# A change to a kernel

A Trainium2 kernel in raw Bass. Each change is traced through the code before it is run; then its result is given, and at the end why.

## The inputs

The reference program's inputs, by name, type and shape:

~~~text
L0_attn_x: float32 [8, 512, 128]
L0_attn_ln_g: float32 [128]
L0_attn_ln_b: float32 [128]
L0_attn_w_xproj: float32 [128, 192]
L0_attn_w_dt: float32 [64, 128]
L0_attn_b_dt: float32 [128]
L0_attn_A_log: float32 [128, 64]
L0_attn_D_ssm: float32 [128]
L0_attn_w_ssm_out: float32 [128, 128]
L0_attn_wq: float32 [128, 128]
L0_attn_wk: float32 [128, 32]
L0_attn_wv: float32 [128, 32]
L0_attn_wo: float32 [128, 128]
L0_attn_rel_bias: float32 [65, 16]
L0_attn_w_wm: float32 [128, 128]
L0_attn_b_wm: float32 [128]
L0_attn_episodic: float32 [1, 512, 16]
L0_attn_w_dc1: float32 [16, 64]
L0_attn_b_dc1: float32 [64]
L0_attn_w_dc2: float32 [64, 128]
L0_attn_b_dc2: float32 [128]
L0_attn_w_imp: float32 [128, 1]
L0_attn_b_imp: float32 [1]
L0_attn_w_conv: float32 [128, 4]
L0_attn_b_conv: float32 [128]
L0_ffn_kernel: float32 [128, 128]
L0_ffn_bias: float32 [128]
L0_ffn_a: float32 [128, 16]
L0_ffn_b: float32 [16, 128]
~~~

## The kernel

This version passes the check below. Parts that the changes do not touch are left out, as marked.

~~~python
from contextlib import ExitStack
import concourse.bass as bass
from concourse import mybir
F32 = mybir.dt.float32
BF16 = mybir.dt.bfloat16
ALU = mybir.AluOpType
ACT = mybir.ActivationFunctionType
AX = mybir.AxisListType
NB = 8
L = 512
D = 128
NT = L // 128
H, KVH, HD = 16, 4, 8
REP = H // KVH
W = 32
NBLK = L // W
HALO = W
LP = L + 2 * HALO
NS = 64
DTR = 64
# ... lines 21 to 24 left out
EPS = 1e-5
MASKED = -1.0e9
BIG = 3.0e38
UNITS = D // 2
GROUPS = UNITS // 4
RW_ATTN, RW_SSM, RW_CONV, RW_MEM, MEM_MIX = 0.2, 0.45, 0.15, 0.2, 0.3
ROUND = 12582912.0
RELPAD = 160
PRE = {n: i for i, n in enumerate(["xaT", "xnT", "dti", "dtpre", "B", "C", "q", "k", "v"])}
MEM = {n: i for i, n in enumerate(["es0", "conv", "es1", "pt0", "es2", "pt1", "es3", "pt2", "pt3"])}
TAIL = {n: i for i, n in enumerate(["proj", "back", "zT", "ffn"])}
N_PRE, N_MEM, N_TAIL = len(PRE), len(MEM), len(TAIL)
JOB_AT = {12: ("t", "back"), 14: ("p", "xaT"), 16: ("p", "xnT"), 18: ("t", "zT"), 20: ("t", "ffn"),
          22: ("p", "dti"), 24: ("p", "dtpre"), 26: ("p", "B"), 28: ("p", "C"), 30: ("m", "es0"),
          36: ("m", "conv"), 38: ("m", "es1"), 41: ("m", "pt0"), 43: ("m", "es2"), 46: ("m", "pt1"),
# ... lines 40 to 45 stand in the diff
      "ln_stats": 3, "ln_aggr": 4, "ln_root": 4, "ln_apply": 11, "scale_xn": 13,
      "softplus_logs": 25, "rounding": 26, "log1p": 26, "dt": 28, "u": 29, "high": 34,
      "r0": 33, "r1": 34, "mid": 39, "lo0": 39, "lo1": 40, "tanh": 37, "gate": 40}
# ... lines 49 to 58 left out
LN = {n: i + 1 for i, n in enumerate(
    ["stats", "aggr", "ve", "r", "vr", "vrr", "ve2", "r2", "xa", "xn"])}
N_LN = len(LN)
SP = {n: i + 1 for i, n in enumerate(
    ["abs", "relu", "exp", "ln", "sum", "lost", "log1p", "dt", "u", "hi0", "hi1", "r0", "r1", "mid0",
     "mid1", "lo0", "lo1"])}
N_SP = len(SP)
# ... lines 66 to 70 left out
N_PROJ = 3 + 4 + REP
N_Q_DMA = KVH * REP
N_V_DMA = 12
def hybrid_block_kernel(nc, x, ln_g, ln_b, w_xproj, w_dt, b_dt, A_log, D_ssm, w_ssm_out, wq, wk, wv,
# ... lines 75 to 77 left out
    with ctx:
        def sb(name, shape, dt=F32):
            return ctx.enter_context(nc.sbuf_tensor(name, shape, dt))
        def sem(name):
            return ctx.enter_context(nc.semaphore(name))
        bank = [ctx.enter_context(nc.psum_tensor(f"bank{i}", [128, 512], F32)) for i in range(8)]
        dtP, uP, yP, sP, ptP, jobP = bank[0:2], bank[2:4], bank[4], bank[5], bank[6], bank[7]
        ident = sb("ident", [128, 128])
        sel_bc = sb("sel_bc", [96, GROUPS, 2, NS], BF16)
        sel_red = sb("sel_red", [128, GROUPS, 32])
        mhalf = sb("mhalf", [128, NT])
        eps_t = sb("eps_t", [128, NT])
        w_dti = sb("w_dti", [D, DTR])
        w_B2 = sb("w_B2", [D, 2, NS])
        w_C2 = sb("w_C2", [D, 2, NS])
        w_dt_s = sb("w_dt_s", [DTR, D])
        wq_s = sb("wq_s", [D, H * HD])
        wv_raw = sb("wv_raw", [D, KVH, HD])
        wk_raw = sb("wk_raw", [D, KVH, HD])
        wk_p = sb("wk_p", [D, KVH, 32])
        wv_p = sb("wv_p", [D, KVH, 32])
        wo_p = sb("wo_p", [128, REP, D])
# ... lines 100 to 105 left out
        g_col, b_col, bdt_col, bconv_col, bwm_col, bdc2_col, dssm_col = (cols[:, i:i + 1] for i in range(7))
# ... lines 107 to 123 left out
        ones_row = sb("ones_row", [1, 128])
# ... lines 125 to 137 left out
        xa = sb("xa", [128, NT, D])
        xn = sb("xn", [128, NT, D])
        xaT = [sb(f"xaT{p}", [D, LP]) for p in range(2)]
        xnT = sb("xnT", [D, L])
        B2 = [sb(f"B2_{p}", [128, L]) for p in range(2)]
        C2 = [sb(f"C2_{p}", [128, L]) for p in range(2)]
        sp_e, sp_r = (t[:, :, :].rearrange("p t d -> p (t d)") for t in (xn, xa))
        sp_l = sb("sp_l", [D, L])
        sp_t = sb("sp_t", [D, L])
        uv = sb("uv", [D, L])
        dti, dtv, res = sp_l[0:DTR, :], sp_t, (sp_e, sp_r)
        parts = [sb(f"parts{i}", [D, 3, L], BF16) for i in range(2)]
        spread = [[sb(f"spread{i}_{p}", [96, 4, L], BF16) for p in range(2)] for i in range(2)]
        qn = sb("qn", [H * HD, L])
        v_tok = sb("v_tok", [128, NT, KVH * 32])
        q4 = sb("q4", [128, NBLK, REP, W])
        k4 = sb("k4", [128, KVH, LP])
        vw = sb("vw", [3 * W, NBLK, KVH, 32])
        dA = sb("dA", [128, 4, L])
        dbx = sb("dbx", [128, 2, L])
        hst = sb("hst", [128, 4, L])
        prod = sb("prod", [128, 8, L])
        yT = sb("yT", [D, L])
# ... lines 161 to 166 left out
        ao4 = sb("ao4", [128, REP, L])
# ... lines 168 to 171 left out
        mprobT = sb("mprobT", [128, 4, L])
        epiT, hidT, decT = mprobT[0:CD, 0, :], mprobT[0:64, 1, :], mprobT[:, 2, :]
        cv_v = sb("cv_v", [D, L])
        cv_a = sb("cv_a", [D, L])
        cs = sb("cs", [D, L])
        fT = sb("fT", [D, L])
# ... lines 178 to 186 left out
        w_first, w_in = sem("w_first"), sem("w_in")
# ... lines 188 to 191 left out
        pool_zeros = sem("pool_zeros")
        w_padded = sem("w_padded")
        w_scaled = sem("w_scaled")
        const_ready = sem("const_ready")
# ... lines 196 to 203 left out
        done = {f: sem(f"{f}_job_done") for f in "pmt"}
        ln_step, sp_step, cv_step, l2_step = sem("ln_step"), sem("sp_step"), sem("cv_step"), sem("l2_step")
        parts_in, q_in, v_in = sem("parts_in"), sem("q_in"), sem("v_in")
# ... lines 207 to 209 left out
        INDEX = {"p": PRE, "m": MEM, "t": TAIL}
        def wait(eng, s, value):
            if isinstance(value, int) and value <= 0:
                return
# ... lines 214 to 219 stand in the diff
            front(0, 0)
            body(0, 0)
            with eng.Fori(0, (NB - 2) // 2) as k:
# ... lines 223 to 228 left out
        def last(B):
            return isinstance(B, int) and B == NB - 1
        INIT = {n: i + 1 for i, n in enumerate(
            ["A_t", "A_e", "A_n", "rel_t", "rel_c",
             "epi_t", "epi_c", "hid", "gelu", "dec", "dec_c", "dec_s", "dec_t", "dec_m",
# ... lines 234 to 239 stand in the diff
            def column(v):
                return v.rearrange("(p a) -> p a", a=1)
            def x_load(b):
                sp.dma_start(x_sb[:, b, :, :], x[b].rearrange("(t p) d -> p t d", p=128)) \
# ... lines 244 to 246 left out
            for dst, src in ((g_col, column(ln_g)), (b_col, column(ln_b)), (w_dti[:, :], w_xproj[:, 0:DTR]),
                             (w_dt_s[:, :], w_dt), (bdt_col, column(b_dt)),
                             (w_B2[:, 0, :], w_xproj[:, DTR:DTR + NS]), (w_B2[:, 1, :], w_xproj[:, DTR:DTR + NS]),
                             (w_C2[:, 0, :], w_xproj[:, DTR + NS:]), (w_C2[:, 1, :], w_xproj[:, DTR + NS:]),
                             (wq_s[:, :], wq), (wk_raw[:, :, :].rearrange("d a b -> d (a b)"), wk),
                             (wv_raw[:, :, :].rearrange("d a b -> d (a b)"), wv)):
                sp.dma_start(dst, src).then_inc(w_first, 16)
                n += 1
                if n == 2:
                    for j in range(2):
                        sp.dma_start(alog2[:, j, :], A_log).then_inc(a_in, 16)
            assert n == N_FIRST_DMA
            sp.dma_start(rel_raw[:, :], rel_bias).then_inc(a_in, 16)
            x_load(1)
            n = 0
            for dst, src in ((bconv_col, column(b_conv)), (bwm_col, column(b_wm)), (bdc2_col, column(b_dc2)),
                             (dssm_col, column(D_ssm)), (wconv_s[:, :], w_conv),
                             (epi[:, :, :], episodic[0].rearrange("(c p) k -> p c k", p=128)),
                             (w_dc1_s[:, :], w_dc1), (bdc1_col[:, :], column(b_dc1)), (w_dc2_s[:, :], w_dc2),
                             (wf[:, :], ffn_w), (fa[:, :], ffn_a), (fb[:, :], ffn_b),
                             (bias_row[:, :], ffn_bias.rearrange("(a n) -> a n", a=1)),
# ... lines 268 to 274 stand in the diff
                    .then_inc(w_in, 16)
                n += 1
            assert n == N_W_DMA
            sp.wait_ge(init, INIT["rel_c"])
            sp.dma_start(rel_dram, relpad[:, :].unsqueeze(1).to_broadcast([H, W, RELPAD])).then_inc(rel_out, 16)
            sp.wait_ge(rel_out, 16)
            flat = rel_dram.rearrange("h q k -> (h q k)")
            for v in range(3):
                for r in range(REP):
                    src = bass.AP(flat.tensor, flat.offset + r * W * RELPAD + W,
                                  [[RELPAD - 1, W], [REP * W * RELPAD, KVH], [1, 3 * W]])
                    sp.dma_start(bias3[r * W:(r + 1) * W, v, :, :], src).then_inc(bias_in, 16)
            def body(B, p):
# ... lines 288 to 292 left out
                if not last(B):
                    front(B + 1, 1 - p)
            def front(B, p):
                wait(sp, u_ready, (B - 1) * UNITS)
                wait(sp, dt_ready, (B - 1) * UNITS)
                for part, made in enumerate(("hi", "mid", "lo")):
                    for i in range(2):
                        wait(sp, sp_step, B * N_SP + SP[f"{made}{i}"])
                        for c in range(4):
                            sp.dma_start(spread[i][p][32 * part:32 * part + 32, c, :],
                                         parts[i][32 * c:32 * c + 32, part, :]).then_inc(parts_in, 16)
                wait(sp, done["p"], job_count("p", B, "q"))
                for g in range(KVH):
                    for r in range(REP):
                        h = g * REP + r
                        sp.dma_start(q4[32 * g:32 * g + HD, :, r, :],
                                     qn[h * HD:(h + 1) * HD, :].rearrange("p (n q) -> p n q", q=W)).then_inc(q_in, 16)
                wait(sp, done["p"], job_count("p", B, "v"))
                for j in range(3):
                    for m in range(4):
                        blocks = [n for n in range(NBLK) if 0 <= n - 1 + j < NBLK and (n - 1 + j) % 4 == m]
                        t0 = (blocks[0] - 1 + j) // 4
                        sp.dma_start(vw[32 * j:32 * j + 32, blocks[0]:blocks[-1] + 1:4, :, :]
                                     .rearrange("p n g h -> p n (g h)"),
                                     v_tok[32 * m:32 * m + 32, t0:t0 + len(blocks), :]).then_inc(v_in, 16)
            def store(B, p):
                wait(sp, out_ready, B + 1)
                dst = out[B] if isinstance(B, int) else out[bass.ds(B, 1)].rearrange("a l d -> (a l) d")
                sp.dma_start(dst.rearrange("(t p) d -> p t d", p=128), outb[:, :, :]).then_inc(out_done, 16)
            run_batches(sp, front, body, store)
            sp.wait_ge(out_done, 16 * NB)
        @block.scalar
        def _(act):
# ... lines 326 to 328 left out
                                           jobP[64 * j:64 * j + 64, 0:D].rearrange("p (g j) -> p g j", j=2)[:, :, j],
                                           ACT.Exp)
            ins.then_inc(init, 1)
# ... lines 332 to 338 stand in the diff
                if s == 0:
                    act.wait_ge(w_in, 16 * N_W_DMA)
                    act.wait_ge(init, INIT["epi_t"])
                    nc.scalar.activation(epiT, jobP[0:CD, :], ACT.Copy).then_inc(init, 1)
                if s == 2:
                    act.wait_ge(init, INIT["hid"])
                    nc.scalar.activation(hidT, jobP[0:64, :], ACT.Gelu, bias=bdc1_col[:, :]).then_inc(init, 1)
                if s == 4:
                    act.wait_ge(init, INIT["dec"])
                    nc.scalar.activation(decT, jobP[:, :], ACT.Identity, bias=bdc2_col).then_inc(init, 1)
                    act.wait_ge(init, INIT["dec_c"])
                    nc.scalar.activation(decTs[:, :], decT, ACT.Copy, scale=float(D) ** -0.5).then_inc(init, 1)
                if s == 6:
                    act.wait_ge(init, INIT["dec_t"])
                    nc.scalar.activation(dec_m[:, :, :].rearrange("p c d -> p (c d)"), jobP[:, :], ACT.Copy,
                                         scale=RW_MEM * MEM_MIX).then_inc(init, 1)
                    nc.scalar.activation(wf_abs[:, :], wf[:, :], ACT.Abs).then_inc(init, 1)
                if s == 10:
                    act.wait_ge(init, INIT["w_bc"])
                    nc.scalar.activation(wsc[:, 0:1], jobP[:, 0:1], ACT.Copy).then_inc(init, 1)
                if s == 12:
                    act.wait_ge(init, INIT["fa_t"])
                    nc.scalar.activation(faT[:, :], jobP[0:RANK, 0:D], ACT.Copy).then_inc(init, 1)
            def scale_xn(B):
                wait(act, ln_step, B * N_LN + LN["xa"])
# ... lines 364 to 395 stand in the diff
                act.wait_ge(sp_step, B * N_SP + SP["exp"])
                nc.scalar.activation(sp_l[:, :], sp_e[:, :], ACT.Ln, bias=1.0).then_inc(sp_step, 1)
                nc.scalar.activation(sp_t[:, :], sp_e[:, :], ACT.Copy, bias=1.0).then_inc(sp_step, 1)
            def high_parts(B):
                wait(act, parts_in, B * 16 * N_PARTS_DMA)
                wait(act, sp_step, B * N_SP + SP["u"])
                for i, v in enumerate((dtv, uv)):
                    nc.scalar.activation(parts[i][:, 0, :], v[:, :], ACT.Copy).then_inc(sp_step, 1)
            def mid_parts(B):
                wait(act, sp_step, B * N_SP + SP["r1"])
                for i in range(2):
                    nc.scalar.activation(parts[i][:, 1, :], res[i][:, :], ACT.Copy).then_inc(sp_step, 1)
            def front(B, p):
                scale_xn(B)
                for name in PRE:
                    if name == "B":
                        softplus_logs(B)
                    if name == "q":
# ... lines 414 to 420 stand in the diff
                i, q = divmod(s, 4)
                wait(act, dt_ready, B * UNITS + s + 1)
                wait(act, scan_done, B * UNITS + s - 3)
                g = GROUPS * q + i
                nc.scalar.activation(dA[:, s % 4, :], dtP[s % 2][:, :], ACT.Exp, scale=A_rep[:, g:g + 1]) \
                    .then_inc(exp_done, 1)
            def y_copy(B):
                wait(act, red_done, (B + 1) * GROUPS)
                wait(act, ready["t"], B * N_TAIL)
                nc.scalar.activation(yT[:, :], yP[:, :], ACT.Copy).then_inc(y_evac, 1)
            def probabilities(B, k, half):
# ... lines 432 to 434 left out
                for g in (2 * half, 2 * half + 1):
                    ins = nc.scalar.activation(prob[:, k % 4, g, :], s_sb[:, k % 2, g, :], ACT.Exp,
                                               bias=nmax[:, k % 2, g:g + 1], scale=-1.0, accum_out=psum_r[:, k % 4, g:g + 1])
                if half == 1:
                    ins.then_inc(p_exp, 1)
            def probT_copy(B, k):
                wait(act, pt_ready, B * NBLK + k + 1)
                wait(act, pv_ready, B * NBLK + k)
                nc.scalar.activation(probT[:, :, :].rearrange("p g t -> p (g t)"), ptP[0:3 * W, :], ACT.Copy) \
                    .then_inc(pt_evac, 1)
            def ao_copy(B, k):
# ... lines 446 to 448 left out
                nc.scalar.activation(ao4[:, :, k * W:(k + 1) * W],
                                     ptP[:, 0:128].rearrange("p (r q) -> p r q", r=REP), ACT.Copy).then_inc(ao_evac, 1)
            def mem_exp(B, t):
# ... lines 452 to 454 left out
                ins = nc.scalar.activation(mprob[:, t % 2, :], jobP[:, :], ACT.Exp, bias=mmx[:, t:t + 1],
# ... lines 456 to 458 left out
                act.sem_inc(done["m"], 1)
            def memT_copy(B, t):
# ... lines 461 to 463 left out
                nc.scalar.activation(mprobT[:, :, t * 128:(t + 1) * 128],
                                     jobP[:, :].rearrange("p (c t) -> p c t", c=4), ACT.Copy).then_inc(done["m"], 1)
            def conv_bias(B):
                wait_job(act, "m", B, "conv")
                nc.scalar.activation(cv_v[:, :], jobP[:, :], ACT.Identity, bias=bconv_col).then_inc(cv_step, 1)
                act.wait_ge(cv_step, B * N_CV + CV["v"])
                act.sem_inc(done["m"], 1)
            def conv_tanh(B):
                nc.scalar.activation(cv_a[:, :], cv_v[:, :], ACT.Tanh, scale=0.5).then_inc(cv_step, 1)
            def proj_copy(B):
                wait_job(act, "t", B, "proj")
                nc.scalar.activation(fT[:, :], jobP[:, :], ACT.Identity, bias=bwm_s[:, :]).then_inc(done["t"], 1)
            def zT_copy(B):
                wait_job(act, "t", B, "zT")
                nc.scalar.activation(zT[:, :], jobP[:, :], ACT.Copy).then_inc(done["t"], 1)
            def empty_job(fam, name, B, p):
                if fam == "p":
                    if not last(B):
                        pre_job(name, B + 1, 1 - p)
                elif name == "zT":
                    if not first(B):
                        zT_copy(B - 1)
                elif name == "conv":
                    conv_bias(B)
                elif name[:2] == "pt":
                    memT_copy(B, int(name[2]))
            def body(B, p):
                for s in range(UNITS):
                    if s + AHEAD < UNITS:
                        unit_exp(B, s + AHEAD)
                    elif not last(B):
# ... lines 495 to 519 left out
                    if not last(B):
# ... lines 521 to 530 left out
                proj_copy(B)
                zT_copy(B)
            run_batches(act, front, body, tail)
# ... lines 534 to 552 stand in the diff
                    wait(pe, done["p"], job_count("p", 0, "v"))
                    transposes([epi[:, c, :] for c in range(4)], CD, 128).then_inc(init, 1)
                if s == 2:
                    pe.wait_ge(init, INIT["epi_c"])
                    mm(jobP[0:64, :], w_dc1_s[:, :], epiT, start=True, stop=True).then_inc(init, 1)
                if s == 4:
                    pe.wait_ge(init, INIT["gelu"])
                    mm(jobP[:, :], w_dc2_s[:, :], hidT, start=True, stop=True).then_inc(init, 1)
# ... lines 561 to 563 left out
                if s == 8:
                    pe.wait_ge(init, INIT["w_max"])
                    nc.tensor.transpose(jobP[0:1, 0:D], wmax[:, :], ident[:, :]).then_inc(init, 1)
                if s == 10:
                    pe.wait_ge(init, INIT["w_max1"])
                    mm(jobP[:, 0:1], ones_row[:, :], wmax1[:, :], start=True, stop=True).then_inc(init, 1)
                if s == 12:
                    pe.wait_ge(init, INIT["w_q3"])
                    nc.tensor.transpose(jobP[0:RANK, 0:D], fa[:, :], ident[:, :]).then_inc(init, 1)
                if s == 13:
                    pe.wait_ge(init, INIT["fa_c"])
                    mm(jobP[:, 0:D], faT[:, :], fb[:, :], start=True, stop=True).then_inc(init, 1)
# ... lines 576 to 579 left out
            def fill(fam, B, name):
                if before[0] is not None:
                    f, b, n = before[0]
                    wait(pe, done[f], job_count(f, b, n))
# ... lines 584 to 615 stand in the diff
                wait(pe, dbx_done, B * UNITS + s - 1)
                mm(uP[s % 2][:, :], sel_bc[:, i, :, :].rearrange("k j n -> k (j n)"), spread[1][p][:, q, :],
                   start=True, stop=True).then_inc(u_ready, 1)
            def unit_dt(B, p, s):
                i, q = divmod(s, 4)
                if s == 0:
                    wait(pe, parts_in, (B + 1) * 16 * N_PARTS_DMA)
                wait(pe, exp_done, B * UNITS + s - 1)
                mm(dtP[s % 2][:, :], sel_bc[:, i, :, :].rearrange("k j n -> k (j n)"), spread[0][p][:, q, :],
# ... lines 625 to 631 stand in the diff
            def y_start(B, p):
                if first(B):
                    pe.wait_ge(w_scaled, 1)
                wait(pe, y_evac, B)
                mm(yP[:, :], ddiag[:, :], xaT[p][:, HALO:HALO + L], start=True, stop=False,
                   skip_group_check=True).then_inc(y_started, 1)
            def reduce_group(B, i):
                wait(pe, prod_done, B * UNITS + 4 * i + 4)
                for q in range(4):
                    ins = mm(yP[32 * q:32 * q + 32, :], sel_red[:, i, :], prod[:, (i % 2) * 4 + q, :], start=False,
                             stop=(i == GROUPS - 1), skip_group_check=True)
                ins.then_inc(red_done, 1)
            def scores(B, p, k):
                if k == 0:
                    wait(pe, done["p"], job_count("p", B, "k"))
                    wait(pe, q_in, (B + 1) * 16 * N_Q_DMA)
                wait(pe, s_max, B * NBLK + k)
                mm(sP[:, 0:KVH * 3 * W], q4[:, k, :, :].rearrange("p r q -> p (r q)"), k4[:, :, k * W:k * W + 3 * W],
                   start=True, stop=True).then_inc(s_ready, 1)
            def prob_transposes(B, k):
                wait(pe, p_norm, B * NBLK + k + 1)
                wait(pe, ao_evac, B * NBLK + k)
                for g in range(KVH):
                    ins = nc.tensor.transpose(ptP[0:3 * W, g * 128:(g + 1) * 128], prob[:, k % 4, g, :], ident[:, :])
                ins.then_inc(pt_ready, 1)
            def values(B, p, k):
# ... lines 658 to 660 left out
                for g in range(KVH):
                    ins = mm(ptP[32 * g:32 * g + 32, 0:128], vw[:, k, g, :], probT[:, g, :], start=True, stop=True)
                ins.then_inc(pv_ready, 1)
            def conv_tap(B, p, tap):
                if tap == 0:
                    fill("m", B, "conv")
                o = HALO - (TAPS - 1) + tap
                ins = mm(jobP[:, :], convdiag[:, tap, :], xaT[p][:, o:o + L], start=(tap == 0), stop=(tap == TAPS - 1))
                if tap == TAPS - 1:
                    filled(ins, "m", B, "conv")
            def mem_job(name, B, p):
                fill("m", B, name)
                if name[:2] == "es":
                    t = int(name[2])
                    ins = mm(jobP[:, :], xaT[p][:, HALO + t * 128:HALO + (t + 1) * 128], decTs[:, :], start=True,
# ... lines 676 to 681 left out
            def project(B, p, n):
                if n == 0:
                    fill("t", B, "proj")
                    ins = mm(jobP[:, :], w_x[:, :], xaT[p][:, HALO:HALO + L], start=True, stop=False)
                elif n == 1:
                    wait(pe, cv_step, (B + 1) * N_CV)
                    ins = mm(jobP[:, :], cs_id[:, :], cs[:, :], start=False, stop=False)
                elif n < 6:
                    wait(pe, done["m"], job_count("m", B, "pt3"))
                    ins = mm(jobP[:, :], dec_m[:, n - 2, :], mprobT[:, n - 2, :], start=False, stop=False)
                elif n < 10:
                    wait(pe, ao_evac, (B + 1) * NBLK)
                    ins = mm(jobP[:, :], wo_p[:, n - 6, :], ao4[:, n - 6, :], start=False, stop=False)
                else:
                    wait(pe, y_evac, B + 1)
                    ins = mm(jobP[:, :], w_ssm[:, :], yT[:, :], start=False, stop=True)
                    filled(ins, "t", B, "proj")
            def tail_job(name, B, p):
                fill("t", B, name)
                if name == "back":
                    wait(pe, done["t"], job_count("t", B, "proj"))
                    ins = transposes([fT[:, t * 128:(t + 1) * 128] for t in range(NT)], 128, 128)
                elif name == "zT":
                    wait(pe, l2_step, B * N_L2 + L2["z"])
                    ins = transposes([z[:, t, :] for t in range(NT)], 128, 128)
                else:
                    wait(pe, done["t"], job_count("t", B, "zT"))
                    for t in range(NT):
                        mm(jobP[:, t * D:(t + 1) * D], zT[:, t * 128:(t + 1) * 128], W2[:, :], start=True,
                           stop=False)
                        ins = mm(jobP[:, t * D:(t + 1) * D], ones_row[:, :], bias_row[:, :], start=False, stop=True)
                filled(ins, "t", B, name)
            def body(B, p):
                before[0] = ("p", B, "v")
                for s in range(UNITS):
                    if s < UNITS - 1:
                        unit_u(B, p, s + 1)
                    elif not last(B):
# ... lines 720 to 722 left out
                    elif not last(B):
# ... lines 724 to 726 left out
                    else:
                        if s == AT["reduce"]:
                            reduce_group(B - 1, GROUPS - 1)
                        if 0 <= s - AT["project"] < N_PROJ:
                            project(B - 1, 1 - p, s - AT["project"])
# ... lines 732 to 744 left out
                    tap = s - JOB_SLOT["conv"] + TAPS - 1
# ... lines 746 to 748 left out
                    if fam == "t" and not first(B):
                        tail_job(name, B - 1, 1 - p)
                    if fam == "p" and not last(B):
# ... lines 752 to 759 stand in the diff
                for name in ("back", "zT", "ffn"):
                    tail_job(name, B, p)
            run_batches(pe, front, body, tail)
# ... lines 763 to 772 stand in the diff
                    v.memset(bias3[:, 0, :, 0:W], -MASKED)
                    v.memset(bias3[:, 2, :, 2 * W:3 * W], -MASKED).then_inc(bias_done, 1)
                    dve.wait_ge(bias_done, 1)
                if s == 2:
                    dve.wait_ge(w_in, 16 * N_W_DMA)
                    v.tensor_scalar(wo_p[:, :, :], wo_p[:, :, :], RW_ATTN, None, ALU.mult)
                    v.tensor_scalar(w_ssm[:, :], w_ssm[:, :], RW_SSM, None, ALU.mult)
                    v.scalar_tensor_tensor(w_x[:, :], w_x[:, :], RW_MEM, ident[:, :], ALU.mult, ALU.add)
                    v.tensor_scalar(cs_id[:, :], ident[:, :], 0.5 * RW_CONV, None, ALU.mult)
                    v.tensor_scalar(bwm_s[:, :], bwm_col, RW_MEM, None, ALU.mult)
                    v.tensor_scalar(ddiag[:, :], ident[:, :], dssm_col, None, ALU.mult).then_inc(w_scaled, 1)
                    for k in range(TAPS):
                        ins = v.tensor_scalar(convdiag[:, k, :], ident[:, :], wconv_s[:, k:k + 1], None, ALU.mult)
# ... lines 786 to 792 left out
                if s == 10:
# ... lines 794 to 796 left out
                    v.tensor_scalar(wsc[:, 1:2], wsc[:, 3:4], 7.0, None, ALU.mult)
                    v.tensor_scalar(wsc[:, 2:3], wsc[:, 0:1], 1.0 / 7.0, None, ALU.mult).then_inc(init, 1)
                    dve.wait_ge(init, INIT["w_s"])
                    v.tensor_scalar(wf_abs[:, :], wf[:, :], wsc[:, 1:2], ROUND, ALU.mult, ALU.add).then_inc(init, 1)
                    dve.wait_ge(init, INIT["w_q1"])
                    v.tensor_scalar(wf_abs[:, :], wf_abs[:, :], ROUND, 7.0, ALU.subtract, ALU.min).then_inc(init, 1)
                    dve.wait_ge(init, INIT["w_q2"])
                    v.tensor_scalar(wf_abs[:, :], wf_abs[:, :], -8.0, wsc[:, 2:3], ALU.max, ALU.mult).then_inc(init, 1)
                if s == 13:
                    dve.wait_ge(init, INIT["ab"])
                    v.tensor_tensor(W2[:, :], wf_abs[:, :], jobP[:, 0:D], ALU.add).then_inc(init, 1)
# ... lines 808 to 816 left out
            def ln_aggr(B):
# ... lines 818 to 821 left out
                v.tensor_scalar(ve[:, :], mv[:, :, 1], EPS, None, ALU.add).then_inc(ln_step, 1)
# ... lines 823 to 826 left out
            def ln_apply(B):
                dve.wait_ge(ln_step, B * N_LN + LN["r2"])
                for t in range(NT):
                    ins = v.tensor_scalar(xa[:, t, :], xin(B)[:, t, :], mv[:, t, 0:1], rr[:, t:t + 1], ALU.subtract,
                                          ALU.mult)
                ins.then_inc(ln_step, 1)
            def softplus_rounding(B):
                dve.wait_ge(sp_step, B * N_SP + SP["sum"])
                v.scalar_tensor_tensor(sp_t[:, :], sp_t[:, :], 1.0, sp_e[:, :], ALU.subtract, ALU.subtract) \
                    .then_inc(sp_step, 1)
            def front(B, p):
                ln_stats(B)
# ... lines 839 to 845 stand in the diff
                wait(dve, u_ready, B * UNITS + s + 1)
                wait(dve, scan_done, B * UNITS + s - 1)
                v.tensor_tensor(dbx[:, s % 2, :], uP[s % 2][:, :], B2[p][:, :], ALU.mult).then_inc(dbx_done, 1)
            def unit_scan(B, s):
# ... lines 850 to 852 left out
                v.tensor_tensor_scan(hst[:, s % 4, :], dA[:, s % 4, :], dbx[:, s % 2, :], 0.0, ALU.mult,
                                     ALU.add).then_inc(scan_done, 1)
# ... lines 855 to 857 left out
            def bias_and_max(B, k):
                row = 0 if k == 0 else 2 if k == NBLK - 1 else 1
                for g in range(KVH):
                    ins = v.tensor_tensor_reduce(s_sb[:, k % 2, g, :], sP[:, g * 3 * W:(g + 1) * 3 * W],
                                                 bias3[:, row, g, :], 1.0, BIG, ALU.add, ALU.min,
# ... lines 863 to 871 left out
            def mem_norm(B, t):
# ... lines 873 to 875 left out
                v.tensor_scalar(mprob[:, t % 2, :], mprob[:, t % 2, :], minv[:, t:t + 1], None, ALU.mult) \
                    .then_inc(m_norm, 1)
            def conv_gate(B):
                wait(dve, cv_step, B * N_CV + CV["tanh"])
                wait(dve, ready["t"], B * N_TAIL - N_TAIL + 1)
                v.scalar_tensor_tensor(cs[:, :], cv_a[:, :], 1.0, cv_v[:, :], ALU.add, ALU.mult).then_inc(cv_step, 1)
            def residual(B):
                wait_job(dve, "t", B, "back")
                v.tensor_tensor(x1[:, :, :], jobP[:, :].rearrange("p (t d) -> p t d", t=NT), xin(B), ALU.add) \
                    .then_inc(l2_step, 1)
                dve.wait_ge(l2_step, B * N_L2 + L2["x1"])
                dve.sem_inc(done["t"], 1)
# ... lines 888 to 892 left out
            def aggr2(B):
# ... lines 894 to 897 left out
                v.tensor_scalar(vz[:, :], mv2[:, :, 1], EPS, None, ALU.add).then_inc(l2_step, 1)
# ... lines 899 to 904 left out
            def output(B):
# ... lines 906 to 910 left out
                dve.sem_inc(done["t"], 1)
            def body(B, p):
                for s in range(UNITS):
                    if s == AT["ln_aggr"] and not last(B):
# ... lines 915 to 948 left out
                    if not last(B):
# ... lines 950 to 963 left out
                output(B)
            run_batches(dve, front, body, tail)
# ... lines 966 to 1036 stand in the diff
                    wait(pool, red_done, B * GROUPS + s // 4 - 1)
                g.tensor_tensor(prod[:, s % 8, :], hst[:, s % 4, :], C2[p][:, :], ALU.mult).then_inc(prod_done, 1)
            def prob_norm(B, k):
                wait(pool, p_inv, B * NBLK + k + 1)
                g.tensor_tensor(prob[:, k % 4, :, :], prob[:, k % 4, :, :],
                                pinv[:, k % 4, :].unsqueeze(2).to_broadcast([128, KVH, 3 * W]), ALU.mult) \
                    .then_inc(p_norm, 1)
            def root2(B):
                wait(pool, l2_step, B * N_L2 + L2["ve"])
                g.tensor_tensor(rz[:, :], vz[:, :], mhalf[:, :], ALU.pow).then_inc(l2_step, 1)
            def body(B, p):
                for s in range(UNITS):
# ... lines 1049 to 1054 left out
                            root2(B - 1)
                    if not last(B):
                        if 0 <= s - AT["ln_root"] < 5:
# ... lines 1058 to 1067 stand in the diff
_INS = ["L0_attn_x", "L0_attn_ln_g", "L0_attn_ln_b", "L0_attn_w_xproj", "L0_attn_w_dt", "L0_attn_b_dt",
        "L0_attn_A_log", "L0_attn_D_ssm", "L0_attn_w_ssm_out", "L0_attn_wq", "L0_attn_wk", "L0_attn_wv",
        "L0_attn_wo", "L0_attn_rel_bias", "L0_attn_w_wm", "L0_attn_b_wm", "L0_attn_episodic", "L0_attn_w_dc1",
        "L0_attn_b_dc1", "L0_attn_w_dc2", "L0_attn_b_dc2", "L0_attn_w_conv", "L0_attn_b_conv", "L0_ffn_kernel",
        "L0_ffn_bias", "L0_ffn_a", "L0_ffn_b"]
def kernel(**inputs):
# ... lines 1074 to 1084 left out
    out = nc.dram_tensor("out_0_dram", (NB, L, D), F32, kind="ExternalOutput").ap()
# ... lines 1086 to 1088 left out
~~~

## The check

Each version is built for the chip and then run in the instruction-level simulator with its race detector on. The run must end, and the outputs must be finite and agree with the reference within bounds. A version can fail by a data race, a semaphore race, a deadlock, NaN or inf, wrong values, a read of memory that it has not written, or a refusal by the build. The simulator fills memory that was never written with NaN and refuses most reads of bytes that still belong to an earlier tile. The race detector takes semaphore waits and drains, with what follows from them, as order. Queue order serves between TensorE's matmuls and transposes, except in the row-tile case below; on another engine it does not order a compute instruction's write after an earlier compute instruction's read, whatever the distance. It also counts as data races, when nothing orders them, two engines on one PSUM bank and 32-partition quadrant, reads included; two matmuls from different row tiles of one tiling mode into one bank and quadrant; and two Pool instructions in which different Q7 cores both read or both write the same 16 partitions, the cores being counted from each operand's start partition. A wait on an engine's compute instruction covers its earlier compute instructions. Most reads of SBUF or PSUM bytes last written under another tensor's name are refused, padding included.

## Change 1, to the kernel above

~~~diff
--- before.py
+++ after.py
@@ -40,6 +40,7 @@
           48: ("m", "es3"), 51: ("m", "pt2"), 53: ("p", "q"), 55: ("m", "pt3"), 57: ("p", "k"),
           62: ("p", "v")}
 EMPTY_LAG = 0
+N_EARLY = 6
 JOB_SLOT = {name: s for s, (_, name) in JOB_AT.items()}
 AT = {"project": 0, "reduce": 3, "y_start": 6, "y_copy": 5, "proj_copy": 10, "residual": 13, "aggr2": 14,
       "root2": 13, "normalise2": 16, "output": 20,
@@ -214,6 +215,8 @@
             eng.wait_ge(s, value)
         def job_count(fam, B, name):
             return B * COUNT[fam] + INDEX[fam][name] + 1
+        def job_bank(front, name):
+            return bank[4 + PRE[name] % 4] if front else jobP
         def wait_job(eng, fam, B, name):
             wait(eng, ready[fam], job_count(fam, B, name))
         def run_batches(eng, front, body, tail):
@@ -234,6 +237,23 @@
              "w_abs", "w_max", "w_maxt", "w_max1", "w_bc", "w_c", "w_r", "w_s", "w_q1", "w_q2", "w_q3",
              "fa_t", "fa_c", "ab", "W2"])}
         N_FIRST_DMA, N_W_DMA = 12, 19
+        def softplus_step(eng, B, name):
+            steps = {"log1p": (sp_l, sp_l, sp_t, ALU.subtract),
+                     "dt": (dtv, sp_l, sp_r, ALU.add),
+                     "u": (uv, dtv, xnT, ALU.mult)}
+            o, a, b, op = steps[name]
+            wait(eng, sp_step, B * N_SP + SP[name] - 1)
+            eng.tensor_tensor(o[:, :], a[:, :], b[:, :], op).then_inc(sp_step, 1)
+        def part_step(eng, B, name):
+            i = int(name[-1])
+            v = (dtv, uv)[i]
+            if name[0] == "r":
+                wait(eng, sp_step, B * N_SP + SP["hi1"] + i)
+                eng.tensor_tensor(res[i][:, :], v[:, :], parts[i][:, 0, :], ALU.subtract).then_inc(sp_step, 1)
+            else:
+                wait(eng, sp_step, B * N_SP + SP["mid1"] + i)
+                eng.tensor_tensor(parts[i][:, 2, :], res[i][:, :], parts[i][:, 1, :], ALU.subtract) \
+                    .then_inc(sp_step, 1)
         block = ctx.enter_context(nc.Block())
         @block.sync
         def _(sp):
@@ -268,7 +288,7 @@
                              (w_ssm[:, :], w_ssm_out), (w_x[:, :], w_wm)):
                 sp.dma_start(dst, src).then_inc(w_in, 16)
                 n += 1
-            sp.wait_ge(const_ready, 1)
+            sp.wait_ge(const_ready, 2)
             for g in range(KVH):
                 sp.dma_start(wo_p[32 * g:32 * g + HD, :, :],
                              wo[g * REP * HD:(g + 1) * REP * HD, :].rearrange("(r h) e -> h r e", r=REP)) \
@@ -332,7 +352,7 @@
             act.wait_ge(init, INIT["A_e"])
             nc.scalar.activation(A_rep[:, :], A_rep[:, :], ACT.Copy, scale=-1.0).then_inc(init, 1)
             act.wait_ge(init, INIT["rel_t"])
-            act.wait_ge(const_ready, 2)
+            act.wait_ge(const_ready, 1)
             nc.scalar.activation(relpad[:, W:W + 2 * W + 1], jobP[0:H, 0:2 * W + 1], ACT.Copy,
                                  scale=-1.0).then_inc(init, 1)
             def setup_step(s):
@@ -364,32 +384,33 @@
                 for t in range(NT):
                     ins = nc.scalar.activation(xn[:, t, :], xa[:, t, :], ACT.Copy, scale=rr2[:, t:t + 1])
                 ins.then_inc(ln_step, 1)
-            def pre_job(name, B, p):
+            def pre_job(name, B, p, front=False):
+                job = job_bank(front, name)
                 wait_job(act, "p", B, name)
                 if name == "xaT":
-                    ins = nc.scalar.activation(xaT[p][:, HALO:HALO + L], jobP[:, :], ACT.Copy)
+                    ins = nc.scalar.activation(xaT[p][:, HALO:HALO + L], job[:, :], ACT.Copy)
                 elif name == "xnT":
-                    ins = nc.scalar.activation(xnT[:, :], jobP[:, :], ACT.Identity, bias=b_col, scale=g_col)
+                    ins = nc.scalar.activation(xnT[:, :], job[:, :], ACT.Identity, bias=b_col, scale=g_col)
                 elif name == "dti":
-                    ins = nc.scalar.activation(dti[:, :], jobP[0:DTR, :], ACT.Copy)
+                    ins = nc.scalar.activation(dti[:, :], job[0:DTR, :], ACT.Copy)
                 elif name in "BC":
-                    ins = nc.scalar.activation((B2 if name == "B" else C2)[p][:, :], jobP[:, :], ACT.Copy)
+                    ins = nc.scalar.activation((B2 if name == "B" else C2)[p][:, :], job[:, :], ACT.Copy)
                 elif name == "dtpre":
-                    nc.scalar.activation(sp_e[:, :], jobP[:, :], ACT.Abs, bias=bdt_col).then_inc(sp_step, 1)
-                    nc.scalar.activation(sp_r[:, :], jobP[:, :], ACT.Relu, bias=bdt_col).then_inc(sp_step, 1)
+                    nc.scalar.activation(sp_e[:, :], job[:, :], ACT.Abs, bias=bdt_col).then_inc(sp_step, 1)
+                    nc.scalar.activation(sp_r[:, :], job[:, :], ACT.Relu, bias=bdt_col).then_inc(sp_step, 1)
                     act.wait_ge(sp_step, B * N_SP + SP["relu"])
                     act.sem_inc(done["p"], 1)
                     return
                 elif name == "k":
                     for g in range(KVH):
                         ins = nc.scalar.activation(k4[32 * g:32 * g + 32, g, HALO:HALO + L],
-                                                   jobP[32 * g:32 * g + 32, :], ACT.Copy)
+                                                   job[32 * g:32 * g + 32, :], ACT.Copy)
                 elif name == "v":
                     wait(act, v_in, B * 16 * N_V_DMA)
-                    ins = nc.scalar.activation(v_tok[:, :, :].rearrange("p t h -> p (t h)"), jobP[:, :], ACT.Copy)
+                    ins = nc.scalar.activation(v_tok[:, :, :].rearrange("p t h -> p (t h)"), job[:, :], ACT.Copy)
                 else:
                     wait(act, q_in, B * 16 * N_Q_DMA)
-                    ins = nc.scalar.activation(qn[:, :], jobP[:, :], ACT.Copy, scale=-float(HD) ** -0.5)
+                    ins = nc.scalar.activation(qn[:, :], job[:, :], ACT.Copy, scale=-float(HD) ** -0.5)
                 ins.then_inc(done["p"], 1)
             def softplus_logs(B):
                 nc.scalar.activation(sp_e[:, :], sp_e[:, :], ACT.Exp, scale=-1.0).then_inc(sp_step, 1)
@@ -414,7 +435,7 @@
                         high_parts(B)
                     if name == "k":
                         mid_parts(B)
-                    pre_job(name, B, p)
+                    pre_job(name, B, p, front=True)
                 for s in range(AHEAD):
                     unit_exp(B, s)
             def unit_exp(B, s):
@@ -534,19 +555,17 @@
         @block.tensor
         def _(pe):
             mm = nc.tensor.matmul
-            def transposes(srcs, rows, step):
+            def transposes(srcs, rows, step, job=jobP):
                 for c, src in enumerate(srcs):
-                    ins = nc.tensor.transpose(jobP[0:rows, c * step:(c + 1) * step], src, ident[:, :])
+                    ins = nc.tensor.transpose(job[0:rows, c * step:(c + 1) * step], src, ident[:, :])
                 return ins
-            pe.wait_ge(const_ready, 2)
+            pe.wait_ge(const_ready, 1)
             pe.wait_ge(a_in, 16 * 3)
             nc.tensor.transpose(jobP[:, 0:D], alog2[:, :, :].rearrange("p j n -> p (j n)"), ident[:, :]).then_inc(init, 1)
             pe.wait_ge(init, INIT["A_n"])
             nc.tensor.transpose(jobP[0:H, 0:2 * W + 1], rel_raw[:, :], ident[0:2 * W + 1, 0:2 * W + 1]).then_inc(init, 1)
             pe.wait_ge(init, INIT["rel_c"])
-            pe.wait_ge(const_ready, 4)
             pe.wait_ge(w_first, 16 * N_FIRST_DMA)
-            pe.wait_ge(w_padded, 1)
             def setup_step(s):
                 if s == 0:
                     pe.wait_ge(w_in, 16 * N_W_DMA)
@@ -584,32 +603,36 @@
             def filled(ins, fam, B, name):
                 ins.then_inc(ready[fam], 1)
                 before[0] = (fam, B, name)
-            def pre_job(name, B, p):
-                fill("p", B, name)
+            def pre_job(name, B, p, front=False):
+                job = job_bank(front, name)
+                if not front:
+                    fill("p", B, name)
+                elif PRE[name] >= 4:
+                    pe.wait_ge(done["p"], PRE[name] - 3)
                 if name == "xaT":
                     wait(pe, ln_step, B * N_LN + LN["xa"])
-                    ins = transposes([xa[:, t, :] for t in range(NT)], 128, 128)
+                    ins = transposes([xa[:, t, :] for t in range(NT)], 128, 128, job)
                 elif name == "xnT":
                     wait(pe, ln_step, B * N_LN + LN["xn"])
-                    ins = transposes([xn[:, t, :] for t in range(NT)], 128, 128)
+                    ins = transposes([xn[:, t, :] for t in range(NT)], 128, 128, job)
                 elif name == "dti":
                     wait(pe, done["p"], job_count("p", B, "xnT"))
-                    ins = mm(jobP[0:DTR, :], w_dti[:, :], xnT[:, :], start=True, stop=True)
+                    ins = mm(job[0:DTR, :], w_dti[:, :], xnT[:, :], start=True, stop=True)
                 elif name == "dtpre":
                     wait(pe, done["p"], job_count("p", B, "dti"))
-                    ins = mm(jobP[:, :], w_dt_s[:, :], dti[:, :], start=True, stop=True)
+                    ins = mm(job[:, :], w_dt_s[:, :], dti[:, :], start=True, stop=True)
                 elif name in "BC":
                     w = w_B2 if name == "B" else w_C2
-                    ins = mm(jobP[:, :], w[:, :, :].rearrange("d j n -> d (j n)"), xnT[:, :], start=True, stop=True)
+                    ins = mm(job[:, :], w[:, :, :].rearrange("d j n -> d (j n)"), xnT[:, :], start=True, stop=True)
                 elif name == "k":
-                    ins = mm(jobP[:, :], wk_p[:, :, :].rearrange("d g h -> d (g h)"), xaT[p][:, HALO:HALO + L],
+                    ins = mm(job[:, :], wk_p[:, :, :].rearrange("d g h -> d (g h)"), xaT[p][:, HALO:HALO + L],
                              start=True, stop=True)
                 elif name == "v":
                     for t in range(NT):
-                        ins = mm(jobP[:, t * 128:(t + 1) * 128], xaT[p][:, HALO + t * 128:HALO + (t + 1) * 128],
+                        ins = mm(job[:, t * 128:(t + 1) * 128], xaT[p][:, HALO + t * 128:HALO + (t + 1) * 128],
                                  wv_p[:, :, :].rearrange("d g h -> d (g h)"), start=True, stop=True)
                 else:
-                    ins = mm(jobP[:, :], wq_s[:, :], xaT[p][:, HALO:HALO + L], start=True, stop=True)
+                    ins = mm(job[:, :], wq_s[:, :], xaT[p][:, HALO:HALO + L], start=True, stop=True)
                 filled(ins, "p", B, name)
             def unit_u(B, p, s):
                 i, q = divmod(s, 4)
@@ -625,7 +648,11 @@
                    start=True, stop=True).then_inc(dt_ready, 1)
             def front(B, p):
                 for name in PRE:
-                    pre_job(name, B, p)
+                    if name == "q":
+                        pe.wait_ge(const_ready, 3)
+                    if name == "k":
+                        pe.wait_ge(w_padded, 1)
+                    pre_job(name, B, p, front=True)
                 for s in range(AHEAD):
                     unit_dt(B, p, s)
                 unit_u(B, p, 0)
@@ -752,8 +779,10 @@
                         pre_job(name, B + 1, 1 - p)
                     if fam == "m" and name != "conv":
                         mem_job(name, B, p)
+                    if last(B) and 0 < s - JOB_SLOT["pt3"] <= N_EARLY:
+                        project(B, p, s - JOB_SLOT["pt3"] - 1)
             def tail(B, p):
-                for n in range(N_PROJ - 1):
+                for n in range(N_EARLY, N_PROJ - 1):
                     project(B, p, n)
                 reduce_group(B, GROUPS - 1)
                 project(B, p, N_PROJ - 1)
@@ -763,10 +792,11 @@
         @block.vector
         def _(dve):
             v = nc.vector
-            dve.wait_ge(const_ready, 2)
-            dve.wait_ge(w_first, 16 * N_FIRST_DMA)
-            v.tensor_copy(wv_p[:, :, 0:HD], wv_raw[:, :, :])
-            v.tensor_copy(wk_p[:, :, 0:HD], wk_raw[:, :, :]).then_inc(w_padded, 1)
+            def pad_weights():
+                dve.wait_ge(const_ready, 2)
+                dve.wait_ge(w_first, 16 * N_FIRST_DMA)
+                v.tensor_copy(wv_p[:, :, 0:HD], wv_raw[:, :, :])
+                v.tensor_copy(wk_p[:, :, 0:HD], wk_raw[:, :, :]).then_inc(w_padded, 1)
             def setup_step(s):
                 if s == 0:
                     dve.wait_ge(bias_in, 16 * 3 * REP)
@@ -839,7 +869,12 @@
                 ln_stats_there(B)
                 ln_aggr(B)
                 ln_apply(B)
+                pad_weights()
                 softplus_rounding(B)
+                for name in ("log1p", "dt", "u"):
+                    softplus_step(v, B, name)
+                for name in ("r0", "r1", "lo0", "lo1"):
+                    part_step(v, B, name)
             def unit_input(B, p, s):
                 if s == 0:
                     wait(dve, done["p"], job_count("p", B, "C"))
@@ -966,71 +1001,54 @@
         @block.gpsimd
         def _(pool):
             g = nc.gpsimd
-            g.memset(wo_p[:, :, :], 0.0).then_inc(const_ready, 1)
-            g.memset(ident[:, :], 0.0)
-            g.memset(sel_bc[:, :, :, :], 0.0)
-            g.memset(sel_red[:, :, :], 0.0)
-            g.memset(wv_p[:, :, :], 0.0)
-            g.memset(q4[:, :, :, :], 0.0)
-            g.memset(wk_p[:, :, :], 0.0)
-            g.memset(ones_row[:, :], 1.0)
+            g.memset(eps_t[:, :], EPS)
+            g.memset(mhalf[:, :], -0.5)
             g.memset(relpad[:, :], -MASKED)
-            g.memset(eps_t[:, :], EPS)
-            g.memset(mhalf[:, :], -0.5).then_inc(pool_zeros, 1)
+            g.memset(ident[:, :], 0.0).then_inc(pool_zeros, 1)
             pool.wait_ge(pool_zeros, 1)
             g.affine_select(out=ident[:, :], in_=ident[:, :], compare_op=ALU.not_equal, fill=1.0, base=0,
                             pattern=[[-1, 128]], channel_multiplier=1).then_inc(const_ready, 1)
-            pool.wait_ge(const_ready, 2)
-            turn = 1
-            for part in range(3):
-                rows = sel_bc[32 * part:32 * part + 32, :, :, :]
-                g.affine_select(out=rows, in_=rows, compare_op=ALU.not_equal, fill=1.0, base=0,
-                                pattern=[[-2, GROUPS], [-1, 2], [0, NS]], channel_multiplier=1) \
-                    .then_inc(pool_zeros, 1)
-                turn += 1
+            def other_constants():
+                g.memset(wo_p[:, :, :], 0.0)
+                g.memset(wv_p[:, :, :], 0.0)
+                g.memset(wk_p[:, :, :], 0.0).then_inc(const_ready, 1)
+                g.memset(k4[:, :, :], 0.0)
+                for p in range(2):
+                    g.memset(xaT[p][:, 0:HALO], 0.0)
+                    g.memset(xaT[p][:, HALO + L:LP], 0.0)
+                g.memset(sel_bc[:, :, :, :], 0.0)
+                g.memset(sel_red[:, :, :], 0.0)
+                g.memset(q4[:, :, :, :], 0.0)
+                g.memset(vw[:, :, :, :], 0.0)
+                g.memset(ones_row[:, :], 1.0).then_inc(pool_zeros, 1)
+                turn = 2
                 pool.wait_ge(pool_zeros, turn)
-            for j in range(2):
-                rows = sel_red[64 * j:64 * j + 64, :, :]
-                g.affine_select(out=rows, in_=rows, compare_op=ALU.not_equal, fill=1.0, base=-j,
-                                pattern=[[-2, GROUPS], [1, 32]], channel_multiplier=0).then_inc(pool_zeros, 1)
-                turn += 1
-                pool.wait_ge(pool_zeros, turn)
-            g.memset(k4[:, :, :], 0.0)
-            g.memset(vw[:, :, :, :], 0.0)
-            for p in range(2):
-                g.memset(xaT[p][:, 0:HALO], 0.0)
-                ins = g.memset(xaT[p][:, HALO + L:LP], 0.0)
-            ins.then_inc(const_ready, 2)
+                for part in range(3):
+                    rows = sel_bc[32 * part:32 * part + 32, :, :, :]
+                    g.affine_select(out=rows, in_=rows, compare_op=ALU.not_equal, fill=1.0, base=0,
+                                    pattern=[[-2, GROUPS], [-1, 2], [0, NS]], channel_multiplier=1) \
+                        .then_inc(pool_zeros, 1)
+                    turn += 1
+                    pool.wait_ge(pool_zeros, turn)
+                for j in range(2):
+                    rows = sel_red[64 * j:64 * j + 64, :, :]
+                    ins = g.affine_select(out=rows, in_=rows, compare_op=ALU.not_equal, fill=1.0, base=-j,
+                                          pattern=[[-2, GROUPS], [1, 32]], channel_multiplier=0)
+                    if j == 0:
+                        ins.then_inc(pool_zeros, 1)
+                        turn += 1
+                        pool.wait_ge(pool_zeros, turn)
+                ins.then_inc(const_ready, 1)
             def ln_root_step(B, n):
                 o, a, b, op = ((rr, ve[:, :], mhalf, ALU.pow), (vr, mv[:, :, 1], rr, ALU.mult),
                                (vr, vr[:, :], rr, ALU.mult), (vr, vr[:, :], eps_t, ALU.add),
                                (rr2, vr[:, :], mhalf, ALU.pow))[n]
                 wait(pool, ln_step, B * N_LN + LN["ve"] + n)
                 g.tensor_tensor(o[:, :], a, b[:, :], op).then_inc(ln_step, 1)
-            def softplus_step(B, name):
-                steps = {"log1p": (sp_l, sp_l, sp_t, ALU.subtract),
-                         "dt": (dtv, sp_l, sp_r, ALU.add),
-                         "u": (uv, dtv, xnT, ALU.mult)}
-                o, a, b, op = steps[name]
-                wait(pool, sp_step, B * N_SP + SP[name] - 1)
-                g.tensor_tensor(o[:, :], a[:, :], b[:, :], op).then_inc(sp_step, 1)
-            def part_step(B, name):
-                i = int(name[-1])
-                v = (dtv, uv)[i]
-                if name[0] == "r":
-                    wait(pool, sp_step, B * N_SP + SP["hi1"] + i)
-                    g.tensor_tensor(res[i][:, :], v[:, :], parts[i][:, 0, :], ALU.subtract).then_inc(sp_step, 1)
-                else:
-                    wait(pool, sp_step, B * N_SP + SP["mid1"] + i)
-                    g.tensor_tensor(parts[i][:, 2, :], res[i][:, :], parts[i][:, 1, :], ALU.subtract) \
-                        .then_inc(sp_step, 1)
             def front(B, p):
                 for n in range(5):
                     ln_root_step(B, n)
-                for name in ("log1p", "dt", "u"):
-                    softplus_step(B, name)
-                for name in ("r0", "r1", "lo0", "lo1"):
-                    part_step(B, name)
+                other_constants()
             def unit_product(B, p, s):
                 wait(pool, scan_done, B * UNITS + s + 1)
                 if s % 4 == 0:
@@ -1058,10 +1076,10 @@
                             ln_root_step(B + 1, s - AT["ln_root"])
                         for name in ("log1p", "dt", "u"):
                             if s == AT[name]:
-                                softplus_step(B + 1, name)
+                                softplus_step(g, B + 1, name)
                         for name in ("r0", "r1", "lo0", "lo1"):
                             if s == AT[name]:
-                                part_step(B + 1, name)
+                                part_step(g, B + 1, name)
             def tail(B, p):
                 root2(B)
             run_batches(pool, front, body, tail)
~~~

### Trace

1. Hunks in order.
- New `N_EARLY = 6`, and `job_bank` picks `bank[4 + PRE[name] % 4]` in the front, `jobP` otherwise.
- `softplus_step` and `part_step` become shared and take an engine: `sp_step`, `sp_l`, `sp_t`, `uv`, `parts`, xn and xa.
- SP waits `const_ready` 2 before the `wo_p` loads; ACT waits 1 before writing `relpad`.
- ACT `pre_job` reads `job`; the front passes `front=True`.
- PE: first wait becomes `const_ready` 1; the waits for 4 and for `w_padded` leave the preamble; `pre_job` uses `job` with `done["p"]` waits; the front waits `const_ready` 3 at q and `w_padded` at k.
- PE, last batch: `project` n=0..5 moves into the body; the tail starts at 6.
- DVE: the weight padding moves into the front, which gains seven softplus and split steps.
- Pool: constants reordered, most into `other_constants` after `ln_root_step`; its front loses seven steps.

2. `const_ready`. Increments: ident's select gives 1, `wk_p`'s memset 2, the second `sel_red` select 3. All come from Pool, in order. Value 1 covers `eps_t`, `mhalf`, `relpad` and ident; PE's transposes and ACT's `relpad` write need no more. Value 2 covers `wo_p`, `wv_p` and `wk_p`, which SP and `pad_weights` need. Value 3 covers the rest, so no waiter asks for more than is made.

3. `pool_zeros`. Ident's memset gives 1; `ones_row` gives 2 with `turn = 2`; three selects give 3, 4, 5, each followed by `pool.wait_ge(pool_zeros, turn)`; j=0 gives 6 and is waited. Program order does not order the Q7 cores, as the Trainium skill's GPSIMD page says. Is the unwaited j=1 select, which starts at partition 64, exposed to the next Pool work? Pool's body work depends on scans, or on `ln_step` of batch 1. DVE reaches batch 1 only after `lo1`, which waits for `mid1`; ACT makes `mid1` after its q copy, and PE's q follows `pe.wait_ge(const_ready, 3)`. The select is therefore complete by then.

4. Removed PE waits. xaT and xnT need ident and `ln_step`; dti, dtpre, B and C need `w_first`, still waited. Could the late `k4` memset overwrite ACT's k copy? That copy waits for `ready["p"]` of k, behind value 3. The q4 and vw loads wait for `done["p"]` of q and v, also behind it. The xaT halo memsets touch columns 0..31 and 544..575, while ACT writes 32..543; conv reads columns 29..31 of them later. `sel_bc` is first read by `unit_dt`, after the loop. For `wk_p` and `wv_p`, `pe.wait_ge(w_padded, 1)` stands before k, and v follows it. That increment is on the second copy and covers the first.

5. Start-up cycle? Pool's `other_constants` waits on `ln_step` ve and Pool's own steps. DVE produces ve before `pad_weights`, which waits `const_ready` 2 and `w_first`. `ln_apply` waits r2, which Pool issues before `other_constants`. SP stops at `const_ready` 2, but the `w_first` loads and `x_load(1)` are issued earlier in the printed order. The call loading x[0] is among left-out lines. No printed edge returns from value 2 or 3 to PE or to SP's later DMAs.

6. Front banks. xaT 4, xnT 5, dti 6, dtpre 7, B 4, C 5, q 6, k 7, v 4. Refill waits are `PRE[name] - 3`: B 1, C 2, q 3, k 4, v 5. ACT completes xaT 1, xnT 2, dti 3, dtpre 4, B 5, so each wait names exactly the previous reader of that bank. For dtpre the `sem_inc` follows a wait on relu, so it is not early. Bank 7 was used in set-up, and PE has waited `INIT["rel_c"]`, behind ACT's last read. Every reader waits `ready["p"]`; ACT and PE are on different banks otherwise.

7. Banks handed to the body. Bank 5: `scores` at k=0 waits for `done["p"]` of k (8), beyond C (6). Bank 6: `prob_transposes` follows `scores` on PE, and q is 7. Bank 4: v's copy is the ninth, yet `y_start` waits only `w_scaled` and `y_evac`. Can it overwrite v or collide with ACT? `setup_step(0)` has `wait(pe, done["p"], job_count("p", 0, "v"))`, and `y_start` is keyed to slot 6. The calling lines are partly left out, but the slot numbers put that wait first. `y_start` itself uses start=True, so stale written-bits are cleared.

8. DVE steps. SP values: lost 6, log1p 7, dt 8, u 9, hi1 11, r0 12, r1 13, mid1 15, lo0 16, lo1 17. DVE waits 6, 7, 8, then 11, 12, then 15, 16. The Trainium skill's VectorE page says the drain does not make a same-engine read after write safe; here `log1p` to `dt` to `u` each wait on the preceding value, and lo0 reads `res[0]` after 15. ACT's hi waits 9 and mid waits 13. The increments form one chain, so no wait can be met by another's increment.
r0 overwrites `sp_e`, last read by the rounding (6); r1 overwrites `sp_r`, last read by dt (8). Both are below the 11 waited. Operands are SBUF, all from partition 0, with fp32 and bf16 legal on VectorE. `wait(eng, ...)` with `nc.vector` calls `wait_ge`, an engine method.

9. Write after read into batch 1. `ln_apply` writes xa (`sp_r`), read by lo1, now on DVE itself, where queue order does not serve. It waits for r2 of batch 1, which Pool issues after DVE's ve increment, which follows lo1 on DVE; completion therefore covers lo1. ACT's xn write waits `LN["xa"]`, later still. `sp_l` and `xnT` rewrites follow ACT's wait for u; `sp_t` follows its wait for r1. Pool's batch 1 write of `uv` waits 17 + 8.

10. DVE's old early wait also guarded ident. `ddiag` and `cs_id` come in set-up after `pad_weights`, whose value 2 includes ident.

11. Early projection. pt3 sits at 55, so s=56..61 run n=0..5 for the last batch. n=0 calls `fill`, waiting for pt3's copy. `project(1)` waits the gate, scheduled at 40; n=2..5 wait pt3. ACT's pt3 copy at slot 55 needs no later PE slot on the printed lines. `jobP` then holds an open group: slots 57 and 62 belong to "p", skipped for the last batch, so nothing refills it. The tail runs 6..9, the reduction, then 10, closing the group. All eleven terms are kept, with parity p as `tail` uses.

12. Forecast. The riskiest new access is `y_start` into bank 4 after v; the v wait in `setup_step(0)` closes it, with some doubt from unseen call lines. Next is `ln_apply` over lo1's operand, closed by the r2 wait. No fault is found, so a pass is expected.

Verdict before the run: it passes the check (chance of passing: 84 in 100).

### Result

The version passed the check.

## Why change 1 passed

A near version failed with a data race:

~~~text
RaceCondition: Single-core race (core 0)
WRITE(q4) without proper synchronization with prior op WRITE(q4) which is Pool instruction #26, but this WRITE is only synchronized with Pool instructions through #18. The current op is SDMA packets on HWDGE queue of SP (qSPDynamicHW) engines 0,1,2,3,4,5,6,7 (#73 on engine 0).
Prior Instruction I-9165 :  PL Memset out=[dt.float32@q4_set:[[2048, 128], [1, 2048]]] mode=Const constant=0 
[cut]
~~~

From that version to this one:

~~~diff
--- before.py
+++ after.py
@@ -649,7 +649,8 @@
             def front(B, p):
                 for name in PRE:
+                    if name == "q":
+                        pe.wait_ge(const_ready, 3)
                     if name == "k":
                         pe.wait_ge(w_padded, 1)
-                        pe.wait_ge(const_ready, 3)
                     pre_job(name, B, p, front=True)
                 for s in range(AHEAD):
~~~

The weakest place is `q4`. Pool clears it in `other_constants`, and SP then writes `q4` by DMA from `qn`. SP itself has no `const_ready` wait at that point: its guard is `wait(sp, done["p"], job_count("p", B, "q"))`. In this version PE runs `pe.wait_ge(const_ready, 3)` before the q job. The last `sel_red` select raises that value after the `q4` memset, so PE's q matmul, `ready["p"]`, ACT's copy into `qn`, `done["p"]` and SP's DMA form one chain behind the memset.

The near version made the same wait at k, one job later. Its q job, and so SP's DMA, could run before value 3. The message names that pair: a Pool Memset of `q4_set` (Pool #26) and an SP DMA write, synchronized with Pool only through #18.

The old kernel was covered by `pe.wait_ge(const_ready, 4)` in PE's preamble, ahead of every front job. The change removed that line.

The deciding rule is the check's: outside TensorE's matmuls and transposes, two writes to the same bytes need order from semaphore waits and drains, with what follows from them. The code supplies that order here. `k4` and `vw` have the same chain through the k and v jobs, and in the near version too the wait stood ahead of both.

On a chip. No chip run of this version is shown, and a pass in the simulator leaves that open.

The trace in hindsight. The forecast was right, and step 4 decided it: "The q4 and vw loads wait for `done["p"]` of q and v, also behind it".

Step 3 is false in "Pool's body work depends on scans, or on `ln_step` of batch 1": `prob_norm` waits `p_inv`, `root2` waits `l2_step`, and the batch 1 softplus and split steps wait `sp_step`.

Step 5 is false as worded in "No printed edge returns from value 2 or 3 to PE or to SP's later DMAs": `pe.wait_ge(const_ready, 3)` and `sp.wait_ge(const_ready, 2)` are such edges. Pool's printed waits before those values need no front job of PE.

Steps 5, 7 and 11 rested partly on left-out lines. The pass settles step 7's doubt about bank 4 for the simulator.

To carry over. When a start-up wait is moved from a preamble into a job sequence, check for each buffer cleared behind it which job's completion releases the next writer, including a DMA on another queue, and that the wait stands before that job.
